# A change to a kernel

A Trainium2 kernel in raw Bass. Each change is traced through the code before it is run; then its result is given, and at the end why.

## The inputs

From the reference program:

~~~python
kernel_name = 'mk_conv_seq_d4_conv_nhwc256_r2_e030a0'
~~~

The reference program's inputs, by name, type and shape:

~~~text
x: float32 [4, 64, 128, 128]
L0_conv_w1: float32 [16, 64]
L0_conv_bn1_gamma: float32 [16]
L0_conv_bn1_beta: float32 [16]
L0_conv_bn1_mean: float32 [16]
L0_conv_bn1_var: float32 [16]
L0_conv_x_min: float32 [16, 4]
L0_conv_x_max: float32 [16, 4]
L0_conv_y_min: float32 [16, 4]
L0_conv_y_max: float32 [16, 4]
L0_conv_bn2_gamma: float32 [64]
L0_conv_bn2_beta: float32 [64]
L0_conv_bn2_mean: float32 [64]
L0_conv_bn2_var: float32 [64]
L1_conv_ln1_w: float32 [4, 64]
L1_conv_ln1_b: float32 [4, 64]
L1_conv_ln2_w: float32 [4, 64]
L1_conv_ln2_b: float32 [4, 64]
L1_conv_w1: float32 [4, 2, 64, 64]
L1_conv_w2: float32 [4, 2, 64, 64]
L1_conv_b1: float32 [4, 2, 64]
L1_conv_b2: float32 [4, 2, 64]
L1_conv_mlp_w1: float32 [4, 64, 256]
L1_conv_mlp_b1: float32 [4, 256]
L1_conv_mlp_w2: float32 [4, 256, 64]
L1_conv_mlp_b2: float32 [4, 64]
L2_conv_w1: float32 [16, 64]
L2_conv_bn1_gamma: float32 [16]
L2_conv_bn1_beta: float32 [16]
L2_conv_bn1_mean: float32 [16]
L2_conv_bn1_var: float32 [16]
L2_conv_x_min: float32 [16, 4]
L2_conv_x_max: float32 [16, 4]
L2_conv_y_min: float32 [16, 4]
L2_conv_y_max: float32 [16, 4]
L2_conv_bn2_gamma: float32 [64]
L2_conv_bn2_beta: float32 [64]
L2_conv_bn2_mean: float32 [64]
L2_conv_bn2_var: float32 [64]
L3_conv_w1: float32 [16, 64]
L3_conv_bn1_gamma: float32 [16]
L3_conv_bn1_beta: float32 [16]
L3_conv_bn1_mean: float32 [16]
L3_conv_bn1_var: float32 [16]
L3_conv_x_min: float32 [16, 4]
L3_conv_x_max: float32 [16, 4]
L3_conv_y_min: float32 [16, 4]
L3_conv_y_max: float32 [16, 4]
L3_conv_bn2_gamma: float32 [64]
L3_conv_bn2_beta: float32 [64]
L3_conv_bn2_mean: float32 [64]
L3_conv_bn2_var: float32 [64]
~~~

## The kernel

This version passes the check below. Parts that the changes do not touch are left out, as marked.

~~~python
from contextlib import ExitStack
import numpy as np
import concourse.bass as bass
from concourse import mybir
F32 = mybir.dt.float32
F16 = mybir.dt.float16
I32 = mybir.dt.int32
ALU = mybir.AluOpType
ACT = mybir.ActivationFunctionType
AX = mybir.AxisListType
P = 128
B, C = 4, 64
NB = 4
K = C // NB
HALF = P // 2
L = 4
HID = 256
HC = HID // P
KW = P // 2 + 1
THR = 0.01
BANK = 512
UNITS = 4 * B
RING = 8
# ... lines 24 to 30 stand in the diff
    n = np.arange(P)
    out = np.zeros((N_CONST, P, P))
    out[DELTA] = n[None, :] - n[:, None]
    out[DELTA_Z] = n[None, :] - z_rows()[:, None]
# ... lines 35 to 40 stand in the diff
    out[IDFT_W][0] = 1 / P
    out[IDFT_W][HALF] = np.cos(turn[HALF]) / P
    out[IDFT_W][HALF + 1:] = -2 * np.sin(turn[1:HALF]) / P
    for h in range(2):
        out[CENTRE][h * C:(h + 1) * C, h * C:(h + 1) * C] = np.eye(C) - 1 / C
    return out.astype(np.float32)
def chain(eng, sem, count, ins):
    count[0] += 1
    ins.then_inc(sem, 1)
    eng.wait_ge(sem, count[0])
def clear(nc, sems):
    nums = sorted(s.num for s in sems)
    starts = [n for n in nums if n - 1 not in nums]
    for a in starts:
        b = a
        while b in nums:
            b += 1
        nc.gpsimd.sem_clear(range(a, b))
def box_layer(nc, layer, const, w, turns, src, dst, zd, s_par, s_z_out):
    tag = f"box{layer}"
    par_before, z_before = layer * 16 * N_PAR, layer * 16 * UNITS // 4
    with ExitStack() as ctx:
        def sb(name, shape):
            return ctx.enter_context(nc.sbuf_tensor(f"{tag}_{name}", shape, F32))
        def psum(name):
            return ctx.enter_context(nc.psum_tensor(f"{tag}_{name}", [P, BANK], F32))
        def sem(name):
            return ctx.enter_context(nc.semaphore(f"{tag}_{name}"))
        banks = [psum(f"bank{i}") for i in range(8)]
        z_banks = (3, 4, 6, 7)
        delta, ident = sb("delta", [P, 2, P]), sb("ident", [P, P])
# ... lines 72 to 92 left out
        s_par1, s_var1, s_sqrt1, s_w1, s_bias1 = (sem(x) for x in ("par1", "var1", "sqrt1", "w1", "bias1"))
        s_par_c = sem("par_c")
        s_step, s_sqrt, s_var = (sem(x) for x in ("step", "sqrt", "var"))
        s_unit = [sem(f"unit{i}") for i in range(RING)]
        s_z_mm, s_z_dve, s_z_act = sem("z_mm"), sem("z_dve"), sem("z_act")
        s_z_first = [sem(f"z_first{b}") for b in range(B)]
        s_z_ld, s_x_ld = [sem(f"z_ld{i}") for i in range(3)], [sem(f"x_ld{i}") for i in range(3)]
        s_raw, s_clip, s_taps, s_bn2 = sem("raw"), sem("clip"), sem("taps"), sem("bn2")
        s_f1, s_h1, s_f2, s_pre, s_sum, s_relu = (sem(n) for n in ("f1", "h1", "f2", "pre", "sum", "relu"))
        s_out = [sem(f"out{i}") for i in range(4)]
# ... lines 103 to 116 left out
        def run(eng, group):
            group(0)
            with eng.Fori(1, GROUPS_K - 2) as i:
# ... lines 120 to 122 left out
        with nc.Block() as block:
            @block.sync
            def _(sp):
                def load_unit(t):
                    b, j = divmod(t, B)
                    if t >= RING:
                        sp.wait_ge(s_z_mm, t - RING + 1)
                    for h in range(2):
                        sp.dma_start(xc[h * C:(h + 1) * C, t % RING, :].rearrange("c (p q) -> c p q", q=P),
                                     src["half"](b, h)[:, j * U_ROWS:(j + 1) * U_ROWS, :]).then_inc(s_unit[t % RING], 16)
                def load_x(k, u):
                    for b in range(B):
                        sp.dma_start(x[:, u, b], src["pcq"](b)[:, bass.ds(k * NB, NB), :]).then_inc(s_x_ld[u], 16)
                def load_z(k, u):
                    sp.dma_start(z[:, u], zd[:, k].rearrange("b p q -> p b q")).then_inc(s_z_ld[u], 16)
                with nc.allow_non_contiguous_dma("small parameters"):
                    for i, n in enumerate(("bn1_gamma", "bn1_var")):
                        sp.dma_start(bn1r[:, i, :], bc(w[n])).then_inc(s_par1, 16)
                    for h in range(2):
                        sp.dma_start(w1t[h * C:(h + 1) * C, :], w["w1"].rearrange("k c -> c k")).then_inc(s_par1, 16)
# ... lines 143 to 146 left out
                    for b in range(B):
                        if b == B - 1:
                            load_x(1, 1)
                        for i in range(4):
                            sp.wait_ge(s_z_out[i], z_before + 16 * (b + 1))
                        sp.dma_start(z[:, 0, b, :], zd[b, 0]).then_inc(s_z_first[b], 16)
# ... lines 153 to 155 left out
                def group(i):
                    for l in range(steps(i)):
                        u, b = divmod(l, B)
                        if b == 0 and not (is_first_group(i) and u == 0) and not beyond(i, u + 2):
                            sp.wait_ge(s_sum, i * GROUP_STEPS + l)
                            load_z(i * 3 + u + 2, (u + 2) % 3)
                            load_x(i * 3 + u + 2, (u + 2) % 3)
                        sp.wait_ge(s_relu, i * GROUP_STEPS + l + 1)
                        sp.dma_start(dst(b)[:, bass.ds((i * 3 + u) * NB, NB), :], o[:, l % 4]).then_inc(s_out[l % 4], 16)
                run(sp, group)
                for i in range(4):
                    sp.wait_ge(s_out[i], 16 * (K * B // 4))
            @block.gpsimd
            def _(pool):
                par = [(bn2[:, i, :], bc(w[n])) for i, n in enumerate(("bn2_gamma", "bn2_beta", "bn2_mean", "bn2_var"))]
                for ax, names in enumerate((("p_max", "p_min"), ("q_max", "q_min"))):
                    for m, n in enumerate(names):
                        par.append((edges[:, ax, m, :], bc(w[n].rearrange("k n -> (k n)"))))
                par += [(delta[:, 0, :], const[DELTA_Z]), (delta[:, 1, :], const[DELTA]), (ident[:], const[IDENT])]
# ... lines 175 to 177 left out
                def store_unit(t):
                    b, part = divmod(t, UNITS // B)
                    pool.wait_ge((s_z_dve, s_z_act)[t % 2], t // 2 + 1)
                    to = zd[b].rearrange("k (t j r) q -> t j k (r q)", t=UNITS // B, j=2 * U_CHUNKS)[part]
                    pool.dma_start(to, zs[:, t % 4, :]).then_inc(s_z_out[t % 4], 16)
                def make_raw(i, u):
                    if not is_first_group(i):
                        pool.wait_ge(s_taps, i * 3 + u - 2)
                    for axis in range(2):
                        e = edges[:, axis, :, bass.ds((i * 3 + u) * NB, NB)]
                        d = delta[:, axis, None, None, :].broadcast_to([P, 2, NB, P])
                        ins = nc.gpsimd.tensor_tensor(raw[:, u, 2 * axis:2 * axis + 2], d,
                                                      e[:, :, :, None].broadcast_to([P, 2, NB, P]), ALU.add)
                    ins.then_inc(s_raw, 1)
# ... lines 192 to 206 left out
            def _(dve):
                n = [0]
                V = nc.vector
                def make_taps(i, u, part):
# ... lines 211 to 215 left out
                    elif part == 1:
# ... lines 217 to 220 left out
                        V.tensor_tensor(taps[:, u].rearrange("p a n i -> p a (n i)"), r[:, :, 0], r[:, :, 1],
                                        ALU.subtract).then_inc(s_taps, 1)
                dve.wait_ge(s_par1, 16 * 4)
                V.memset(w1bd[:], 0.0)
                V.tensor_scalar(inv1[:], bn1r[:, 1, :], BN1_EPS, None, ALU.add).then_inc(s_var1, 1)
# ... lines 226 to 228 left out
                for h in range(2):
                    V.tensor_tensor(w1bd[h * C:(h + 1) * C, h * K:(h + 1) * K], w1t[h * C:(h + 1) * C, :],
                                    inv1[h * C:(h + 1) * C, :], ALU.mult).then_inc(s_w1, 1)
                dve.wait_ge(s_par_c, 16 * 4)
                V.tensor_scalar(inv1c[:], bn1c[:, 0:1], BN1_EPS, None, ALU.add).then_inc(s_var, 1)
# ... lines 234 to 237 left out
                V.tensor_tensor(bias1[:, 1:2], bn1c[:, 3:4], bias1[:, 0:1], ALU.subtract).then_inc(s_bias1, 1)
                def second_bn():
                    dve.wait_ge(s_par, par_before + 16 * N_PAR)
                    V.tensor_scalar(t2[:, 0, :], bn2[:, 3, :], BN2_EPS, None, ALU.add).then_inc(s_var, 1)
# ... lines 242 to 251 left out
                    V.tensor_tensor(scale2, t2[:, 0, :], t2[:, 2, :], ALU.mult).then_inc(s_bn2, 1)
# ... lines 253 to 270 left out
                def group(i):
                    for l in range(steps(i)):
# ... lines 273 to 278 left out
                        V.tensor_tensor(summed[:, l % 2], pre[:, l % 2], res, ALU.add).then_inc(s_sum, 1)
# ... lines 280 to 284 left out
            def _(act):
# ... lines 286 to 303 left out
                def second_bn(i, l):
# ... lines 305 to 309 left out
                    for n in range(NB):
                        ins = nc.scalar.activation(pre[:, l % 2, n], banks[2 + l % 3][:, n * P:(n + 1) * P], ACT.Relu,
                                                   bias=affine_k[:, u, 1, n:n + 1], scale=affine_k[:, u, 0, n:n + 1])
                    ins.then_inc(s_pre, 1)
                def group(i):
                    for l in range(steps(i)):
# ... lines 316 to 319 left out
                        nc.scalar.activation(half1[:, l % 2], banks[l % 2].rearrange("p (n i) -> p n i", n=NB),
                                             ACT.Copy).then_inc(s_h1, 1)
# ... lines 322 to 328 left out
            def _(pe):
                pe.wait_ge(s_w1, 2)
                for t in range(UNITS):
# ... lines 332 to 334 left out
                    for j in range(U_CHUNKS):
                        mm = nc.tensor.matmul(banks[z_banks[t % 4]][j * 2 * K:(j + 1) * 2 * K, :], w1bd[:],
                                              xc[:, t % RING, j * BANK:(j + 1) * BANK], start=True, stop=True)
                    mm.then_inc(s_z_mm, 1)
# ... lines 339 to 351 left out
                def second(i, l):
# ... lines 353 to 358 left out
                    if turns:
                        for j in range(NB):
                            nc.tensor.transpose(banks[5 + l % 3][:, j * P:(j + 1) * P], x[:, u, b, j, :], ident[:])
                    pe.wait_ge(s_h1, i * GROUP_STEPS + l + 1)
                    for j in range(NB):
                        h, t = half1[:, l % 2, j, :], taps[:, u, 1, j, :]
                        mm = nc.tensor.matmul(banks[2 + l % 3][:, j * P:(j + 1) * P], t if turns else h,
                                              h if turns else t, start=True, stop=True)
                    mm.then_inc(s_f2, 1)
# ... lines 368 to 375 left out
        clear(nc, [s_par1, s_par_c, s_var1, s_sqrt1, s_w1, s_bias1, s_step, s_sqrt, s_var, s_z_mm, s_z_dve, s_z_act]
# ... lines 377 to 385 left out
GROUPS = C // 4
HB = 8
BLOCKS = P // HB
STRIP = 2
SH = HB * STRIP
STRIPS = BLOCKS // STRIP
LOADS = 4
POOL_SHARE = 24
# ... lines 394 to 396 left out
RSQRT_GUESS = 0x5F3759DF
# ... lines 398 to 403 left out
def root_step(nc, dve, step, n, view, j):
    V = nc.vector
    total, total_sq, v, r, mean = (view(q) for q in range(5))
    if j:
        dve.wait_ge(step, n[0])
    if j == 0:
        V.tensor_scalar(mean, total, 1.0 / C, None, ALU.mult)
        ins = V.scalar_tensor_tensor(out=v, in0=total, scalar=-1.0 / (C * C), in1=total, op0=ALU.mult, op1=ALU.mult)
    elif j == 1:
        ins = V.scalar_tensor_tensor(out=v, in0=total_sq, scalar=1.0 / C, in1=v, op0=ALU.mult, op1=ALU.add)
    elif j == 2:
        ins = V.tensor_scalar(v, v, 0.0, LN_EPS, ALU.max, ALU.add)
    elif j == 3:
        ins = V.tensor_scalar(r.bitcast(I32), v.bitcast(I32), 1, None, ALU.logical_shift_right)
    elif j == 4:
        ins = V.tensor_scalar(r.bitcast(I32), r.bitcast(I32), -1.0, float(RSQRT_GUESS), ALU.mult, ALU.add)
    elif j % 3 == 2:
        ins = V.tensor_tensor(total, r, r, ALU.mult)
    elif j % 3 == 0:
        ins = V.scalar_tensor_tensor(out=total, in0=total, scalar=-0.5, in1=v, op0=ALU.mult, op1=ALU.mult)
    else:
        ins = V.scalar_tensor_tensor(out=r, in0=total, scalar=1.5, in1=r, op0=ALU.add, op1=ALU.mult)
    n[0] += 1
    return ins.then_inc(step, 1)
def inverse_std(nc, dve, step, n, view, between={}):
    for j in range(ROOT_STEPS):
        root_step(nc, dve, step, n, view, j)
        if j in between:
            between[j]()
    dve.wait_ge(step, n[0])
# ... lines 434 to 439 left out
def afno_layers(nc, const, w, src, dst):
    with ExitStack() as ctx:
        def sb(name, shape, dtype=F32):
            return ctx.enter_context(nc.sbuf_tensor(f"a_{name}", shape, dtype))
        def sem(name):
            s = ctx.enter_context(nc.semaphore(f"a_{name}"))
            sems.append(s)
            return s
        sems = []
        bank = [ctx.enter_context(nc.psum_tensor(f"a_bank{i}", [P, BANK], F32)) for i in range(8)]
        x = sb("x", [P, C, P])
        y = sb("y", [P, C, P])
        m1 = y
        m2 = sb("m2", [P, C, P])
        m2_flat = m2[:].rearrange("p c h -> p (c h)")
# ... lines 455 to 462 stand in the diff
        mag = sb("mag", [P, 2, 4, 2, C])
        top = sb("top", [P, 2, 4, C])
        im = sb("im", [P, 2, 4, C])
        xc = sb("xc", [P, 2, C, HB])
        y2 = sb("y2", [P, 2, HB, C])
        y2s = sb("y2s", [P, 2, HB, 2, C], F16)
        yc = sb("yc", [P, 2, HB * P], F16)
        squares = iy
# ... lines 471 to 478 stand in the diff
        ln1 = sb("ln1", [P, 2])
        ln2 = sb("ln2", [P, 2])
        up, up_s = sb("up", [P, HID]), sb("up_s", [P, HID])
        up_w = sb("up_w", [P, 2, HID], F16)
        ident16 = sb("ident16", [P, P], F16)
        up_b = sb("up_b", [P, 2 * HC])
        down = sb("down", [P, HC, C])
        down_b = sb("down_b", [P, 1])
        s_part, s_store = [sem(f"part{i}") for i in range(LOADS)], [sem(f"store{i}") for i in range(LOADS)]
# ... lines 488 to 494 stand in the diff
        s_zero = sem("zero")
        s_fw, s_g_dve, s_g_act = sem("fw"), sem("g_dve"), sem("g_act")
        s_fh, s_xf, s_mix1, s_o1, s_mix2, s_o2 = (sem(n) for n in ("fh", "xf", "mix1", "o1", "mix2", "o2"))
        s_mag, s_top, s_masked, s_m = sem("mag"), sem("top"), sem("masked"), sem("m")
        s_ih, s_iy = sem("ih"), [sem("iy_dve"), sem("iy_act")]
        s_iw, s_x = sem("iw"), sem("x")
        s_mean, s_root, s_xc, s_high = sem("mean"), sem("root"), sem("xc"), sem("high")
# ... lines 502 to 507 stand in the diff
            eng.wait_ge(s_y2, i + 1)
# ... lines 509 to 531 stand in the diff
                    for i, cs in enumerate(parts):
                        act.wait_ge(s_part[i], 16)
                        nc.scalar.activation(squares[:, cs, :], y[:, cs, :], ACT.Square).then_inc(s_squares, 1)
                    for i in (0, 1):
                        act.wait_ge(s_store[i], 16)
                        nc.scalar.activation(x[:, parts[i], :], y[:, parts[i], :], ACT.Copy).then_inc(s_copied[i], 1)
                @block.gpsimd
                def _(pool):
                    for i in (2, 3):
                        pool.wait_ge(s_part[i], 16)
                        pool.wait_ge(s_store[i], 16)
# ... lines 543 to 551 stand in the diff
                    for i in range(first, GROUPS):
                        if i % (GROUPS // LOADS) == 0:
                            pe.wait_ge(s_part[i * LOADS // GROUPS], 16)
                        mm = nc.tensor.matmul(bank[0][:], ident[:], y[:, 4 * i:4 * i + 4, :].rearrange("p c h -> p (c h)"),
                                              start=i == first, stop=i == last)
                    mm.then_inc(s_pe_sums, 1)
                @block.vector
                def _(dve):
                    n = [0]
                    V = nc.vector
                    dve.wait_ge(s_part[0], 16)
                    V.tensor_reduce(whole[:, 0, :], y[:, parts[0], :].rearrange("p c h -> p h c"), AX.X, ALU.add
                                    ).then_inc(s_sums, 1)
                    for i, cs in enumerate(parts):
                        dve.wait_ge(s_squares, i + 1)
                        V.tensor_reduce(sums[:, :, i], squares[:, cs, :].rearrange("p c h -> p h c"), AX.X, ALU.add
                                        ).then_inc(s_sums, 1)
                    dve.wait_ge(s_pe_sums, 1)
                    chain(dve, s_step, n, V.tensor_reduce(whole[:, 2, :], four(bank[0][:]).rearrange("p a h -> p h a"),
                                                          AX.X, ALU.add))
                    dve.wait_ge(s_sums, LOADS + 1)
                    V.tensor_tensor(whole[:, 0, :], whole[:, 0, :], whole[:, 2, :], ALU.add)
# ... lines 574 to 584 stand in the diff
            with nc.Block() as block:
                @block.sync
                def _(sp):
                    with nc.allow_non_contiguous_dma("small weights"):
                        loads = []
                        for t, n in ((mix1, "w1"), (mix2, "w2")):
                            for rows in range(2):
                                for cols in range(2):
                                    loads.append((t[rows * C:(rows + 1) * C, cols * C:(cols + 1) * C],
                                                  w[n][l, (rows + cols) % 2]))
# ... lines 595 to 608 left out
                                          w["mlp_b2"][l].rearrange("(c a) -> c a", a=1)))
                        assert len(loads) == N_WLOAD
                        for o, i in loads:
                            sp.dma_start(o, i).then_inc(s_w, 16)
                    if last:
                        sp.wait_ge(s_ih, GROUPS)
                        for i, cs in enumerate(parts):
                            sp.dma_start(y[:, cs, :], src[(b + 1) % B][:, cs, :]).then_inc(s_part[i], 16)
                        sp.wait_ge(s_res, BLOCKS)
                        for i in STORE_ORDER:
# ... lines 619 to 626 stand in the diff
                        if t < 2:
                            pool.wait_ge(s_mean, t + 1)
                        else:
                            pool.wait_ge(s_root, root_count(1, t))
                        if i >= 2:
                            pool.wait_ge(s_y2, i - 1)
                        mean = stat[:, 4, t % 3, 0, i % STRIP * HB:(i % STRIP + 1) * HB]
                        nc.gpsimd.tensor_tensor(xc[:, i % 2], x[:, :, hs], mean[:, None, :].broadcast_to([P, C, HB]),
# ... lines 635 to 644 stand in the diff
                    for p in range(PAIRS):
                        for i in (2 * p, 2 * p + 1):
                            if 2 <= i + 1 < BLOCKS:
                                low_part(nc.gpsimd, i + 1)
                            if i + 3 < BLOCKS:
                                centre(i + 3)
                        if not last and 3 <= p < STRIPS + 2:
                            next_y(p - 3)
                @block.vector
# ... lines 654 to 660 stand in the diff
                            chain(dve, s_step, n, V.tensor_scalar(mix1[C:P, 0:C], mix1[C:P, 0:C], -1.0, None, ALU.mult))
                            V.tensor_scalar(mix1_s[:], mix1[:], ln1[:, 0:1], None, ALU.mult)
                            chain(dve, s_step, n, V.tensor_scalar(up_s[:], up[:], ln2[:, 0:1], W_SCALE, ALU.mult,
                                                                  ALU.mult))
                            chain(dve, s_step, n, V.tensor_copy(up_w[:, 0, :], up_s[:]))
# ... lines 666 to 674 stand in the diff
                    V.scalar_tensor_tensor(out=mix1_b0[:], in0=bank[5][:, 0:1], scalar=float(P), in1=mix1_b[:],
                                           op0=ALU.mult, op1=ALU.add)
                    V.tensor_tensor(up_b[:, HC:2 * HC], bank[5][:, 1:1 + HC], up_b[:, 0:HC], ALU.add
                                    ).then_inc(s_wready, 1)
                    for t in range(N_CHUNK + 3):
                        if t < N_CHUNK:
                            k = chunk(t)
                            dve.wait_ge(s_fh, t + 1)
                            if t >= 2:
                                dve.wait_ge(s_mix1, t - 1)
                            V.tensor_copy(xf[:, t % 2, 0:k * P], bank[2 + t % 2][:, 0:k * P]).then_inc(s_xf, 1)
                        j = t - 2
                        if 0 <= j < N_CHUNK:
# ... lines 688 to 692 left out
                            V.tensor_tensor(o2[:, j % 2, 0:k].rearrange("p k r c -> p k (r c)"),
                                            four(bank[6 + j % 2][:])[:, 0:k],
                                            mix2_b[:].rearrange("p r c -> p (r c)")[:, None, :
                                            ].broadcast_to([P, k, P]), ALU.add).then_inc(s_o2, 1)
                        j = t - 3
                        if 0 <= j < N_CHUNK:
# ... lines 699 to 704 left out
                            V.scalar_tensor_tensor(
                                out=m1[:, :, col:col + k].rearrange("p c k -> p k c"),
                                in0=top[:, j % 2, 0:k], scalar=THR, in1=o2[:, j % 2, 0:k, 0],
                                op0=ALU.is_gt, op1=ALU.mult)
                            if j >= 2:
                                dve.wait_ge(s_m, j - 1)
                            V.scalar_tensor_tensor(
                                out=im[:, j % 2, 0:k], in0=top[:, j % 2, 0:k], scalar=THR,
                                in1=o2[:, j % 2, 0:k, 1], op0=ALU.is_gt, op1=ALU.mult).then_inc(s_masked, 1)
                    for i in range(0, GROUPS, 2):
                        dve.wait_ge(s_ih, i + 1)
                        V.tensor_copy(iy[:, 4 * i:4 * i + 4, :], four(bank[0][:])).then_inc(s_iy[0], 1)
                    def first_residual(i):
                        xb = x[:, :, i * HB:(i + 1) * HB]
                        dve.wait_ge(s_iw, i + 1)
                        V.tensor_tensor(xb, bank[inverse_bank(i)].rearrange("p (c h) -> p c h", h=HB), xb,
                                        ALU.add).then_inc(s_x, 1)
                    def normalise(i):
# ... lines 723 to 727 left out
                        r = stat[:, 3, t % 3, 0, i % STRIP * HB:(i % STRIP + 1) * HB]
                        V.tensor_tensor(y2[:, i % 2].rearrange("p h c -> p c h"), xc[:, i % 2],
                                        r[:, None, :].broadcast_to([P, C, HB]), ALU.mult).then_inc(s_y2, 1)
                    def second_residual(i):
                        xb = x[:, :, i * HB:(i + 1) * HB].rearrange("p c (q k) -> p k q c", q=2)
                        dve.wait_ge(s_back, i + 1)
                        V.tensor_tensor(xb, bank[1].rearrange("p (k q c) -> p k q c", q=2, c=C), xb, ALU.add
                                        ).then_inc(s_res, 1)
                    def sum_up(kind, t, slot):
                        dve.wait_ge((s_x, s_res)[kind - 1], (t + 1) * STRIP)
                        if kind == 2 and t >= 3:
                            dve.wait_ge(s_y, t - 2)
                        V.tensor_reduce(stat[:, 0, slot, kind - 1], x[:, :, t * SH:(t + 1) * SH].rearrange(
                            "p c h -> p h c"), AX.X, ALU.add)
                    def sum_squares(kind, t, slot, buffer):
                        dve.wait_ge(s_sq[buffer], square_count(kind, t))
                        V.tensor_reduce(stat[:, 1, slot, kind - 1], sq[:, buffer].rearrange("p c h -> p h c"), AX.X,
                                        ALU.add).then_inc(s_sq_read[buffer], 1)
                        dve.wait_ge(s_sq_read[buffer], square_count(kind, t))
                    def mean_ready():
                        dve.wait_ge(s_step, n[0])
# ... lines 749 to 753 left out
                    inverse_std(nc, dve, s_step, n, lambda q: stat[:, q, 0, 0, :],
# ... lines 755 to 762 left out
                    inverse_std(nc, dve, s_step, n, lambda q: stat[:, q, 1, 0, :], {0: mean_ready})
                    dve.sem_inc(s_root, 2)
                    sum_up(1, 2, 2)
                    for p in range(PAIRS):
                        mine = [(kind, t) for kind, t in ((1, p + 2), (2, p - 2))
                                if 0 <= t < STRIPS and kind in kinds_taken]
                        slot = (p + 2) % 3
                        kinds = slice(mine[0][0] - 1, mine[-1][0]) if mine else None
                        def root(lo, hi):
                            for j in range(lo, hi):
                                if mine:
                                    root_step(nc, dve, s_step, n, lambda q: stat[:, q, slot, kinds, :], j)
                        for odd in range(2):
# ... lines 776 to 782 left out
                            else:
                                for kind, t in mine:
# ... lines 785 to 788 left out
                            root(9, 11) if odd else root(1, 3)
                            if i + AHEAD < BLOCKS:
                                first_residual(i + AHEAD)
                            root(11, ROOT_STEPS) if odd else root(3, 5)
                        if mine:
                            dve.wait_ge(s_step, n[0])
                            dve.sem_inc(s_root, 1)
                        for kind, t in ((1, p + 3), (2, p - 1)):
                            if 0 <= t < STRIPS and kind in kinds_taken:
# ... lines 798 to 812 stand in the diff
                        if j < N_CHUNK:
                            cols = chunk(j) * P
                            act.wait_ge(s_mix1, j + 1)
                            if j >= 2:
                                act.wait_ge(s_mix2, j - 1)
                            first = 0
                            if j == 0:
                                A(o1[:, 0, 0:1], bank[4][:, 0:1], ACT.Relu, bias=mix1_b0[:])
                                first = 1
                            A(o1[:, j % 2, first:cols], bank[4 + j % 2][:, first:cols], ACT.Relu, bias=mix1_b[:]
                              ).then_inc(s_o1, 1)
                        j = t - 2
                        if 0 <= j < N_CHUNK:
# ... lines 826 to 829 left out
                            A(mag[:, j % 2, 0:k], o2[:, j % 2, 0:k], ACT.Abs).then_inc(s_mag, 1)
                        j = t - 3
                        if 0 <= j < N_CHUNK:
                            k, col = chunk(j), 4 * j
                            act.wait_ge(s_masked, j + 1)
                            ins = A(m2[:, :, col:col + k].rearrange("p c k -> p k c"), im[:, j % 2, 0:k],
                                    ACT.Copy, scale=-1.0)
                            if j < N_CHUNK - 1:
                                lo = 1 if j == 0 else 0
                                to = slice(HALF + col + lo, HALF + col + 4)
                                A(m1[:, :, to].rearrange("p c k -> p k c"), im[:, j % 2, lo:4], ACT.Copy)
                                ins = A(m2[:, :, to], m1[:, :, col + lo:col + 4], ACT.Copy)
                            ins.then_inc(s_m, 1)
                    for i in range(1, GROUPS, 2):
                        act.wait_ge(s_ih, i + 1)
                        A(iy[:, 4 * i:4 * i + 4, :], four(bank[1][:]), ACT.Copy).then_inc(s_iy[1], 1)
                    def square(kind, t, buffer):
# ... lines 847 to 849 left out
                        A(sq[:, buffer], x[:, :, t * SH:(t + 1) * SH], ACT.Square).then_inc(s_sq[buffer], 1)
                    def transposed(i):
# ... lines 852 to 854 left out
                        A(yc[:, i % 2, :], bank[2][:].bitcast(F16), ACT.Copy).then_inc(s_yc, 1)
                    def high_part(i):
# ... lines 857 to 859 left out
                        A(y2s[:, i % 2, :, 0, :], y2[:, i % 2], ACT.Copy).then_inc(s_high, 1)
# ... lines 861 to 866 left out
                    for i in range(2 * PAIRS):
                        if i < BLOCKS:
                            for j in range(4):
# ... lines 870 to 872 left out
                                A(hidden[:, i % 2, j, :], bank[4 + j][:], ACT.Gelu, scale=1.0 / W_SCALE,
# ... lines 874 to 878 left out
                        if 0 <= i - 1 < BLOCKS:
                            act.wait_ge(s_down, i)
                            if i >= 3:
                                act.wait_ge(s_back, i - 2)
                            A(delta[:, (i - 1) % 2, :], bank[3][:], ACT.Identity, bias=down_b[:]
                              ).then_inc(s_delta, 1)
                        if i % 2:
                            for kind, t in ((1, i // 2 + 3), (2, i // 2 - 1)):
                                if 0 <= t < STRIPS and kind in kinds_taken:
                                    square(kind, t, kind - 1)
                @block.tensor
# ... lines 890 to 899 stand in the diff
                    M(bank[7][:, 0:P], centre[:], mix1_s[:], start=True, stop=True)
                    M(bank[5][:, 0:1], mix1[0:C, :], ln1[0:C, 1:2], start=True, stop=True)
                    for j in range(HC):
                        mm = M(bank[5][:, 1 + j:2 + j], up[0:C, j * P:(j + 1) * P], ln2[0:C, 1:2], start=True,
                               stop=True)
                    mm.then_inc(s_wfold, 1)
# ... lines 906 to 922 stand in the diff
                            if j == 0:
                                pe.wait_ge(s_wready, 1)
                            pe.wait_ge(s_xf, j + 1)
                            if j >= 2:
                                pe.wait_ge(s_o1, j - 1)
                            cols = chunk(j) * P
                            M(bank[4 + j % 2][:, 0:cols], mix1_fold[:], xf[:, j % 2, 0:cols], start=True, stop=True
                              ).then_inc(s_mix1, 1)
                        j = i - 2
                        if 0 <= j < N_CHUNK:
# ... lines 933 to 935 left out
                            for k in range(chunk(j)):
                                mm = M(bank[6 + j % 2][:, k * P:(k + 1) * P], o1[:, j % 2, k * P:(k + 1) * P],
                                       mix2[:], start=True, stop=True)
                            mm.then_inc(s_mix2, 1)
                    pe.wait_ge(s_m, N_CHUNK)
                    for i in range(GROUPS):
                        if i >= 2:
                            pe.wait_ge(s_iy[i % 2], i // 2)
                        for c in range(4):
                            to = bank[i % 2][:, c * P:(c + 1) * P]
                            M(to, m1[:, 4 * i + c, :], cos[:], start=True, stop=False)
                            mm = M(to, m2[:, 4 * i + c, :], sin[:], start=False, stop=True)
                        mm.then_inc(s_ih, 1)
                    pe.wait_ge(s_iy[0], GROUPS // 2)
                    pe.wait_ge(s_iy[1], GROUPS // 2)
                    def inverse(i):
                        if i >= AHEAD:
                            pe.wait_ge(s_x, inverse_before(i) + 1)
                        M(bank[inverse_bank(i)][:], idft_w[:], iy[:, :, i * HB:(i + 1) * HB], start=True, stop=True
                          ).then_inc(s_iw, 1)
                    def turn(i):
# ... lines 957 to 959 left out
                        for h in range(HB):
                            mm = nc.tensor.transpose(bank[2][:].bitcast(F16)[:, h * P:(h + 1) * P],
                                                     y2s[:, i % 2, h].rearrange("p r c -> p (r c)"), ident16[:])
                        mm.then_inc(s_tr, 1)
                    def mlp_up(i):
                        pe.wait_ge(s_yc, i + 1)
                        for j in range(4):
# ... lines 967 to 970 left out
                            for part in range(2):
                                mm = M(bank[4 + j][:], up_w[:, part, j % HC * P:(j % HC + 1) * P],
                                       yc[:, i % 2, j // HC * BANK:(j // HC + 1) * BANK], start=part == 0,
                                       stop=part == 1)
                            mm.then_inc(s_up, 1)
                    def mlp_down(i):
# ... lines 977 to 979 left out
                        for j in range(4):
                            chunk, half = divmod(j, 2)
                            mm = M(bank[3][half * C:(half + 1) * C, :], down[:, chunk, :],
                                   hidden[:, i % 2, half * HC + chunk, :], start=chunk == 0, stop=chunk == HC - 1)
                        mm.then_inc(s_down, 1)
                    def turn_back(i):
# ... lines 986 to 989 left out
                        for k in range(HB // 2):
                            mm = nc.tensor.transpose(bank[1][:, k * P:(k + 1) * P],
                                                     delta[:, i % 2, k * P:(k + 1) * P], ident[:])
                        mm.then_inc(s_back, 1)
                    for i in range(AHEAD):
                        inverse(i)
                    turn(0)
                    for i in range(BLOCKS + 2):
# ... lines 998 to 1005 left out
                        if i + 1 < BLOCKS:
                            turn(i + 1)
                        if 1 <= i - 1 < BLOCKS:
                            mlp_down(i - 1)
            clear(nc, sems)
            nc.all_engine_barrier()
        with nc.Block() as block:
            @block.sync
            def _(sp):
                for i, cs in enumerate(parts):
                    sp.dma_start(y[:, cs, :], src[0][:, cs, :]).then_inc(s_part[i], 16)
                    sp.sem_inc(s_store[i], 16)
# ... lines 1018 to 1022 left out
        with nc.Block() as block:
            @block.sync
            def _(sp):
                for i in range(LOADS):
                    sp.wait_ge(s_store[i], 16)
                    sp.wait_ge(s_part[i], 16)
        clear(nc, (*s_part, *s_store))
# ... lines 1030 to 1036 left out
def build(nc, ins, out):
    const = ins["constants"]
    part = {t: {n: ins[f"{t}_{n}"] for n in names} for t, names in LAYER_INPUTS.items()}
# ... lines 1040 to 1043 left out
    x = ins["x"]
    def edges(w, p, q):
        return w | {"p_max": w[p + "_max"], "p_min": w[p + "_min"], "q_max": w[q + "_max"], "q_min": w[q + "_min"]}
    def from_turned(t):
        return {"pcq": lambda b: t[b], "half": lambda b, h: t[b, h * HALF:(h + 1) * HALF].rearrange("w c h -> c w h")}
    with nc.semaphore("par") as s_par, ExitStack() as ctx:
        s_z_out = [ctx.enter_context(nc.semaphore(f"z_out{i}")) for i in range(4)]
        box_layer(nc, 0, const, edges(part["L0_conv"], "x", "y"), True,
                  {"pcq": lambda b: x[b].rearrange("c h w -> h c w"), "half": lambda b, h: x[b, :, h * HALF:(h + 1) * HALF]},
# ... lines 1053 to 1058 left out
def kernel(**inputs):
# ... lines 1060 to 1063 left out
    arrays = {n: np.ascontiguousarray(inputs[n]) for n in names}
# ... lines 1065 to 1071 left out
~~~

## The check

Each version is built for the chip and then run in the instruction-level simulator with its race detector on. The run must end, and the outputs must be finite and agree with the reference within bounds. A version can fail by a data race, a semaphore race, a deadlock, NaN or inf, wrong values, a read of memory that it has not written, or a refusal by the build. The simulator fills memory that was never written with NaN and refuses most reads of bytes that still belong to an earlier tile.

## Change 1, to the kernel above

~~~diff
--- before.py
+++ after.py
@@ -24,7 +24,7 @@
 U_ROWS = HALF // 4
 U_CHUNKS = U_ROWS * P // BANK
 BN1_EPS, BN2_EPS, LN_EPS = 1e-5, 1e-3, 1e-5
-DELTA_Z, DELTA, IDENT, DFT_W, COS, SIN, IDFT_W, CENTRE, N_CONST = range(9)
+DELTA_Z, DELTA, IDENT, DFT_W, DFT_H, COS, SIN, IDFT_W, CENTRE, N_CONST = range(10)
 def z_rows():
     return np.arange(P).reshape(2, UNITS // B, U_CHUNKS, -1).transpose(1, 2, 0, 3).reshape(-1)
 def constants():
@@ -35,6 +35,8 @@
     out[IDENT] = np.eye(P)
     turn = 2 * np.pi * (np.outer(n, n) % P) / P
     out[COS], out[SIN] = np.cos(turn), np.sin(turn)
+    out[DFT_H] = np.cos(turn)
+    out[DFT_H][HALF + 1:] = -np.sin(turn[HALF + 1:])
     out[DFT_W][:, :KW] = np.cos(turn[:, :KW]) / P
     out[DFT_W][:, KW:] = -np.sin(turn[:, 1:KW - 1]) / P
     out[IDFT_W][:HALF] = 2 * np.cos(turn[:HALF]) / P
@@ -455,8 +457,9 @@
         hidden = m2_flat[:, 0:8 * BANK].rearrange("p (r i n) -> p r i n", r=2, i=4)
         delta = m2_flat[:, 8 * BANK:10 * BANK].rearrange("p (r n) -> p r n", r=2)
         sq = m2_flat[:, 10 * BANK:10 * BANK + 2 * C * SH].rearrange("p (k c h) -> p k c h", k=2, c=C)
-        g = sb("g", [P, KW, 3, C])
+        g = sb("g", [P, KW, 2, C])
         iy = g[:].rearrange("p k r c -> p (k r c)")[:, 0:C * P].rearrange("p (c h) -> p c h", c=C)
+        upper = sb("upper", [P, 2, C, SH])
         xf = sb("xf", [P, 2, BANK])
         o1 = sb("o1", [P, 2, BANK])
         o2 = sb("o2", [P, 2, 4, 2, C])
@@ -471,8 +474,8 @@
         sums = sb("sums", [P, P, LOADS])
         whole = sb("whole", [P, 5, P])
         stat = sb("stat", [P, 5, 3, 2, SH])
-        ident, dft_w, cos, sin, idft_w, centre = (sb(n, [P, P]) for n in
-                                                  ("ident", "dft_w", "cos", "sin", "idft_w", "centre"))
+        ident, dft_w, dft_h, cos, sin, idft_w, centre = (
+            sb(n, [P, P]) for n in ("ident", "dft_w", "dft_h", "cos", "sin", "idft_w", "centre"))
         mix1, mix1_s, mix1_fold, mix2 = (sb(n, [P, P]) for n in ("mix1", "mix1_s", "mix1_fold", "mix2"))
         mix1_b, mix1_b0 = sb("mix1_b", [P, 1]), sb("mix1_b0", [P, 1])
         mix2_b = sb("mix2_b", [P, 2, C])
@@ -488,7 +491,7 @@
         sems.clear()
         s_const, s_w, s_sums, s_squares = sem("const"), sem("w"), sem("sums"), sem("squares")
         s_copied = [sem(f"copied{i}") for i in range(LOADS)]
-        s_pe_sums, s_std = sem("pe_sums"), sem("std")
+        s_pe_sums, s_std, s_pool_std = sem("pe_sums"), sem("std"), sem("pool_std")
         s_step = sem("step")
         s_sq, s_sq_read, s_y = [sem("sq0"), sem("sq1")], [sem("sq_read0"), sem("sq_read1")], sem("y")
         s_wscaled, s_wfold, s_wready = sem("wscaled"), sem("wfold"), sem("wready")
@@ -502,6 +505,19 @@
         s_low = [sem("low_dve"), sem("low_pool")]
         s_y2, s_tr, s_yc, s_up, s_hid, s_down, s_delta, s_back, s_res = (
             sem(n) for n in ("y2", "tr", "yc", "up", "hid", "down", "delta", "back", "res"))
+        def four(a):
+            return a.rearrange("p (a b) -> p a b", a=4)
+        def fold(eng, cs, rows, temp):
+            mirrored = slice(P - rows.start, P - rows.stop, -1)
+            eng.tensor_tensor(y[:, cs, rows], y[:, cs, mirrored], temp, ALU.subtract)
+            return eng.tensor_tensor(y[:, cs, mirrored], y[:, cs, mirrored], temp, ALU.add)
+        def copy_spectrum(i, copy, negate):
+            ps, cs = four(bank[i % 4][:]), slice(4 * i, 4 * i + 4)
+            re, im = ps[:, :, 0:KW].rearrange("p c k -> p k c"), ps[:, :, KW:P].rearrange("p c k -> p k c")
+            copy(g[HALF:P, 1:KW - 1, 0, cs], im[HALF:P])
+            negate(g[HALF:P, :, 1, cs], re[HALF:P])
+            copy(g[0:HALF + 1, :, 0, cs], re[0:HALF + 1])
+            return copy(g[0:HALF + 1, 1:KW - 1, 1, cs], im[0:HALF + 1])
         def wait_low(eng, i):
             eng.wait_ge(s_low[i >= 2], i + 1 if i < 2 else i - 1)
         def low_part(eng, i):
@@ -509,23 +525,31 @@
             eng.wait_ge(s_high, i + 1)
             eng.tensor_tensor(y2s[:, i % 2, :, 1, :], y2[:, i % 2], y2s[:, i % 2, :, 0, :], ALU.subtract
                               ).then_inc(s_low[i >= 2], 1)
-        def four(a):
-            return a.rearrange("p (a b) -> p a b", a=4)
         with nc.Block() as block:
             @block.sync
             def _(sp):
-                for t, i in ((ident, IDENT), (dft_w, DFT_W), (cos, COS), (sin, SIN), (idft_w, IDFT_W), (centre, CENTRE)):
+                for t, i in ((ident, IDENT), (dft_w, DFT_W), (dft_h, DFT_H), (cos, COS), (sin, SIN),
+                             (idft_w, IDFT_W), (centre, CENTRE)):
                     sp.dma_start(t[:], const[i]).then_inc(s_const, 16)
-                sp.wait_ge(s_const, 16 * 6)
+                sp.wait_ge(s_const, 16 * 7)
             @block.vector
             def _(dve):
-                dve.wait_ge(s_const, 16 * 6)
+                dve.wait_ge(s_const, 16 * 7)
                 nc.vector.tensor_copy(ident16[:], ident[:])
         clear(nc, (s_const,))
         nc.all_engine_barrier()
         parts = [slice(i * C // LOADS, (i + 1) * C // LOADS) for i in range(LOADS)]
         STORE_ORDER = (2, 3, 0, 1)
         def image_in():
+            lower, higher = slice(0, HALF + 1), slice(HALF + 1, P)
+            def normalised(eng, cs):
+                for rows, to in ((lower, y), (higher, squares)):
+                    ins = eng.tensor_tensor(
+                        to[:, cs, rows], x[:, cs, rows],
+                        whole[:, 3, None, rows].broadcast_to([P, cs.stop - cs.start, rows.stop - rows.start]), ALU.mult)
+                return ins
+            def fold_image(eng, cs):
+                fold(eng, cs, higher, squares[:, cs, higher])
             with nc.Block() as block:
                 @block.scalar
                 def _(act):
@@ -543,9 +567,9 @@
                         nc.gpsimd.tensor_copy(x[:, parts[i], :], y[:, parts[i], :]).then_inc(s_copied[i], 1)
                     pool.wait_ge(s_std, 1)
                     pool.wait_ge(s_copied[3], 1)
-                    cs = slice(C - POOL_SHARE, C)
-                    nc.gpsimd.tensor_tensor(y[:, cs, :], x[:, cs, :],
-                                            whole[:, 3, None, :].broadcast_to([P, POOL_SHARE, P]), ALU.mult)
+                    normalised(nc.gpsimd, slice(C - POOL_SHARE, C)).then_inc(s_pool_std, 1)
+                    pool.wait_ge(s_pool_std, 1)
+                    fold_image(nc.gpsimd, slice(C - POOL_SHARE, C))
                 @block.tensor
                 def _(pe):
                     first, last = GROUPS // LOADS, GROUPS - 1
@@ -574,11 +598,12 @@
                     chain(dve, s_step, n, V.tensor_reduce(whole[:, 1, :], sums[:], AX.X, ALU.add))
                     inverse_std(nc, dve, s_step, n, lambda q: whole[:, q, :])
                     dve.sem_inc(s_std, 1)
-                    for i, cs in enumerate((parts[0], parts[1], slice(C // 2, C - POOL_SHARE))):
+                    mine = slice(0, C - POOL_SHARE)
+                    for i in range(3):
                         dve.wait_ge(s_copied[i], 1)
-                        V.tensor_tensor(y[:, cs, :], x[:, cs, :],
-                                        whole[:, 3, None, :].broadcast_to([P, cs.stop - cs.start, P]), ALU.mult)
-            clear(nc, (*s_part, *s_store, *s_copied, s_squares, s_sums, s_pe_sums, s_std, s_step))
+                    chain(dve, s_step, n, normalised(V, mine))
+                    fold_image(V, mine)
+            clear(nc, (*s_part, *s_store, *s_copied, s_squares, s_sums, s_pe_sums, s_std, s_pool_std, s_step))
             nc.all_engine_barrier()
         def afno_block(l, last):
             kinds_taken = (1,) if last else (1, 2)
@@ -619,8 +644,11 @@
                             sp.dma_start(dst[b][:, parts[i], :], x[:, parts[i], :]).then_inc(s_store[i], 16)
                 @block.gpsimd
                 def _(pool):
-                    nc.gpsimd.memset(g[:, 0, 1, :], 0.0)
-                    nc.gpsimd.memset(g[:, KW - 1, 1, :], 0.0).then_inc(s_zero, 1)
+                    nc.gpsimd.memset(g[0:HALF, 0:KW:KW - 1, 1, :], 0.0)
+                    nc.gpsimd.memset(g[HALF:P, 0:KW:KW - 1, 0, :], 0.0).then_inc(s_zero, 1)
+                    pool.wait_ge(s_g_dve, GROUPS // 2)
+                    pool.wait_ge(s_g_act, GROUPS // 2)
+                    nc.gpsimd.memset(g[HALF:HALF + 1, 0:KW:KW - 1, 1, :], 0.0).then_inc(s_zero, 1)
                     pool.wait_ge(s_w, 16 * N_WLOAD)
                     def centre(i):
                         hs, t = slice(i * HB, (i + 1) * HB), i // STRIP
@@ -635,10 +663,18 @@
                                                 ALU.subtract).then_inc(s_xc, 1)
                     def next_y(t):
                         hs = slice(t * SH, (t + 1) * SH)
+                        std = stat[:, 3, (t + 1) % 3, 1, :][:, None, :]
                         pool.wait_ge(s_root, root_count(2, t))
-                        nc.gpsimd.tensor_tensor(y[:, :, hs], x[:, :, hs],
-                                                stat[:, 3, (t + 1) % 3, 1, :][:, None, :].broadcast_to([P, C, SH]),
-                                                ALU.mult).then_inc(s_y, 1)
+                        to = y[:, :, hs] if t < STRIPS // 2 else upper[:, t % 2]
+                        if t == STRIPS // 2:
+                            nc.gpsimd.tensor_tensor(y[:, :, HALF:HALF + 1], x[:, :, HALF:HALF + 1],
+                                                    std[:, :, 0:1].broadcast_to([P, C, 1]), ALU.mult)
+                        nc.gpsimd.tensor_tensor(to, x[:, :, hs], std.broadcast_to([P, C, SH]), ALU.mult
+                                                ).then_inc(s_y, 1)
+                        if t >= STRIPS // 2:
+                            skip = 1 if t == STRIPS // 2 else 0
+                            pool.wait_ge(s_y, t + 1)
+                            fold(nc.gpsimd, slice(0, C), slice(t * SH + skip, (t + 1) * SH), upper[:, t % 2, :, skip:])
                     centre(0)
                     centre(1)
                     centre(2)
@@ -654,7 +690,8 @@
                 def _(dve):
                     n = [0]
                     V = nc.vector
-                    for i in range(GROUPS):
+                    dve.wait_ge(s_zero, 1)
+                    for i in range(0, GROUPS, 2):
                         if i == GROUPS - 2:
                             dve.wait_ge(s_w, 16 * N_WLOAD)
                             V.tensor_scalar(mix2[C:P, 0:C], mix2[C:P, 0:C], -1.0, None, ALU.mult)
@@ -666,9 +703,7 @@
                             V.tensor_tensor(up_w[:, 1, :], up_s[:], up_w[:, 0, :], ALU.subtract
                                             ).then_inc(s_wscaled, 1)
                         dve.wait_ge(s_fw, i + 1)
-                        ps, cs = four(bank[i % 2][:]), slice(4 * i, 4 * i + 4)
-                        V.tensor_copy(g[:, :, 0, cs], ps[:, :, 0:KW].rearrange("p c k -> p k c"))
-                        V.tensor_copy(g[:, 1:KW - 1, 1, cs], ps[:, :, KW:P].rearrange("p c k -> p k c")
+                        copy_spectrum(i, V.tensor_copy, lambda o, a: V.tensor_scalar(o, a, -1.0, None, ALU.mult)
                                       ).then_inc(s_g_dve, 1)
                     dve.wait_ge(s_wfold, 1)
                     V.tensor_copy(mix1_fold[:], bank[7][:, 0:P])
@@ -798,15 +833,19 @@
                                 sum_up(kind, t, (p + 3) % 3)
                     if not last:
                         hs = slice((STRIPS - 1) * SH, P)
-                        V.tensor_tensor(y[:, :, hs], x[:, :, hs], stat[:, 3, STRIPS % 3, 1, :][:, None, :].broadcast_to(
-                            [P, C, SH]), ALU.mult)
+                        dve.wait_ge(s_y, STRIPS - 1)
+                        chain(dve, s_step, n, V.tensor_tensor(
+                            upper[:, 1], x[:, :, hs], stat[:, 3, STRIPS % 3, 1, :][:, None, :].broadcast_to([P, C, SH]),
+                            ALU.mult))
+                        fold(V, slice(0, C), hs, upper[:, 1])
                 @block.scalar
                 def _(act):
                     A = nc.scalar.activation
-                    for i in range(GROUPS):
-                        act.wait_ge(s_g_dve, i + 1)
-                        A(g[:, :, 2, 4 * i:4 * i + 4], g[:, :, 0, 4 * i:4 * i + 4], ACT.Copy, scale=-1.0
-                          ).then_inc(s_g_act, 1)
+                    act.wait_ge(s_zero, 1)
+                    for i in range(1, GROUPS, 2):
+                        act.wait_ge(s_fw, i + 1)
+                        copy_spectrum(i, lambda o, a: A(o, a, ACT.Copy), lambda o, a: A(o, a, ACT.Copy, scale=-1.0)
+                                      ).then_inc(s_g_act, 1)
                     act.wait_ge(s_wready, 1)
                     for t in range(1, N_CHUNK + 3):
                         j = t - 1
@@ -890,10 +929,10 @@
                 def _(pe):
                     M = nc.tensor.matmul
                     for i in range(GROUPS):
-                        if i >= 2:
-                            pe.wait_ge(s_g_dve, i - 1)
+                        if i >= 4:
+                            pe.wait_ge((s_g_dve, s_g_act)[i % 2], i // 2 - 1)
                         for c in range(4):
-                            mm = M(bank[i % 2][:, c * P:(c + 1) * P], y[:, 4 * i + c, :], dft_w[:], start=True,
+                            mm = M(bank[i % 4][:, c * P:(c + 1) * P], y[:, 4 * i + c, :], dft_w[:], start=True,
                                    stop=True)
                         mm.then_inc(s_fw, 1)
                     pe.wait_ge(s_wscaled, 1)
@@ -906,17 +945,15 @@
                     for i in range(N_CHUNK + 2):
                         if i < N_CHUNK:
                             if i == 0:
-                                pe.wait_ge(s_g_dve, GROUPS)
-                                pe.wait_ge(s_g_act, GROUPS)
-                                pe.wait_ge(s_zero, 1)
+                                pe.wait_ge(s_g_dve, GROUPS // 2)
+                                pe.wait_ge(s_g_act, GROUPS // 2)
+                                pe.wait_ge(s_zero, 2)
                             if i >= 2:
                                 pe.wait_ge(s_xf, i - 1)
                             for k in range(chunk(i)):
                                 kw = 4 * i + k
-                                to = bank[2 + i % 2][:, k * P:(k + 1) * P]
-                                M(to, g[:, kw, 0:2, :].rearrange("p r c -> p (r c)"), cos[:], start=True, stop=False)
-                                mm = M(to, g[:, kw, 1:3, :].rearrange("p r c -> p (r c)"), sin[:], start=False,
-                                       stop=True)
+                                mm = M(bank[2 + i % 2][:, k * P:(k + 1) * P],
+                                       g[:, kw].rearrange("p r c -> p (r c)"), dft_h[:], start=True, stop=True)
                             mm.then_inc(s_fh, 1)
                         j = i - 1
                         if 0 <= j < N_CHUNK:
~~~

### Trace

1. The diff in order.
- Constants: `DFT_H` is added and `N_CONST` becomes 9. Row n of `dft_h` is cos for n ≤ 64 and -sin above.
- Buffers: `g` shrinks from 3 slots to 2, `upper` [P,2,64,16] and `dft_h` are new, and so is semaphore `s_pool_std`.
- Helpers: `fold` and `copy_spectrum` are new, and `four` moves up. The constant load count goes to 7.
- `image_in`: normalise in two pieces, then fold.
- Block, pool: three memsets of `g`; `next_y` uses `upper` and folds.
- Block, DVE and ACT: even and odd spectrum groups, and the last strip folds on DVE.
- Block, PE: banks `i % 4`, new waits, one matmul per kw.

2. Space and names. `g` loses 65*64*4 = 16640 B per partition. `upper` adds 8192 and `dft_h` 512, so the total falls. `iy` needs 8192 floats and `g` has 65*128 = 8320, so the view fits. Seven DMAs of 16 meet `16 * 7`. `four` is defined before `copy_spectrum` is called.

3. Are the mirrored slices right? For rows 65..127 the slice is (63, 0, -1), 63 elements, pairing 65 with 63 and 127 with 1. Strip t=4 with skip 1 has rows 65..79 and slice (63, 48, -1), 15 elements; temp `upper[:, 0, :, 1:]` has 15. Strip t=5: rows 80..95, mirror 48..33. Strip t=7: rows 112..127, slice (16, 0, -1), 16 elements. No stop goes below zero. The patterns have a negative free-dim step, and the Trainium skill counts step ±1 as an ordinary vector pattern.

4. Is the algebra that of the DFT? After the fold, row k ≤ 63 holds y_k + y_(128-k), and row 128-k holds y_k - y_(128-k); rows 0 and 64 stay plain. The needed real part is re·cos + im·sin. The sine part pairs to d_im·sin(k), and `-np.sin(turn[128-k])` equals +sin(k). Upper rows hold im in slot 0. The imaginary part is im·cos - re·sin, and upper rows hold -re in slot 1. Row 64 must carry (re, im) with cos; `out[DFT_H][HALF + 1:]` leaves row 64 at cos. The values agree.

5. Is every byte of `g` written correctly? Upper slot 0: kw 1..63 from `im[HALF:P]`, kw 0 and 64 by the memset over 64..127. Upper slot 1: all kw by negate. Lower slot 0: all kw. Lower slot 1: kw 1..63 by copy, ends by the memset over 0..63. Partition 64: the upper writes come first, then the copies over 0:65 replace slot 0 everywhere and slot 1 at kw 1..63. Slot 1 at kw 0 and 64 still has -re there, and the third memset clears it after `s_g_dve` 8 and `s_g_act` 8. PE waits `s_zero` 2 before reading. Nothing is left over.

6. Same-engine overwrite on partition 64: the first two instructions start at partition 64 and the third at 0. The Trainium skill says ScalarE and VectorE queues are strict FIFO, and models a vector instruction as held when its start quadrant differs from the previous output's. Here it moves from quadrant 2 to 0, so the third DVE write follows the others. On ACT only FIFO order covers the two copies. These are write-after-write pairs; neither instruction reads the other's result. A detector stricter than the queue would be a residual risk.

7. Do the zero memsets race with the copies? DVE and ACT both begin with `wait_ge(s_zero, 1)`, and the increment sits on the second memset. The second increment cannot come before both engines have finished their groups, so the wait for 1 has one possible increment. Pool waits for 8 and 8, while DVE's last even group 14 waits only on `s_w` loads from sync, on its own `s_step` counts and on `s_fw`. No cycle forms.

8. PSUM rotation. PE writes groups 0..3 into banks 0..3 with no wait. i=4: `s_g_dve` ≥ 1, group 0 drained from bank 0. i=5: `s_g_act` ≥ 1, group 1 from bank 1. i=10: `s_g_dve` ≥ 4, group 6 from bank 2. i=15: `s_g_act` ≥ 6, the sixth odd group, 11, from bank 3. DVE reads only banks 0 and 2 and ACT only 1 and 3, so they never collide. Banks 2 and 3 are reused for `s_fh` after waits for 8 and 8. Weight folding uses banks 7 and 5.

9. The single matmul per kw: stationary `g[:, kw]` is 128x128, moving `dft_h`, `start=True, stop=True`. Output is still (r c) by kh, as the xf copy expects. `iy` overwrites `g` only after `s_ih`, which follows `s_m` and all these matmuls.

10. `image_in`. Pool waits `s_std`, which follows the DVE reductions that consumed `squares` and the PE sums that read `y`. ACT copies guard `y` through `s_copied`: DVE channels 0..39 touch parts 0, 1, 2 and `range(3)` waits for all. Pool channels 40..63 are parts 2 and 3, copied by pool itself. The fold reads both pieces; pool waits `s_pool_std` 1, DVE waits through `chain`. Channels split at 40, so the engines are disjoint. In `fold` the first op reads the mirrored rows and the second rewrites them in place, index for index: write-after-read in one queue. On Pool each core keeps its own 16 partitions.

11. `next_y` on Pool runs t=0..6. t<4 writes `y` rows 0..63; t=4 also writes row 64. Before each fold, `wait_ge(s_y, t + 1)` covers the multiply and every earlier strip. The fold of t=4 writes rows 49..63 and 65..79. Does reusing `upper[:, 0]` at t=6 hurt t=4's fold? No: `wait_ge(s_y, 6)` at t=5 covers t=5's multiply and every earlier strip, t=4's fold included, before t=6 writes `upper[:, 0]`. The stat slot is released at `s_y` t-2 after the multiply, and the row-64 multiply comes before it.

12. The last strip on DVE: `wait_ge(s_y, 7)` is reached by t=6. Could t=5's fold still read `upper[:, 1]`? A Pool instruction completes when all eight cores have finished, and each core reaches t=6's multiply only after its share of t=5's fold. So it is closed. t=6's fold may run beside DVE: it touches rows 96..111, 17..32 and `upper[:, 0]`; DVE touches 112..127, 1..16 and `upper[:, 1]`. y[16] was written at t=1, inside `s_y`. The multiply before the fold is chained. Both final folds carry no semaphore, but `clear` with `all_engine_barrier` follows the Block before PE reads `y`.

13. Weighing. No certain fault appears in the printed lines. The riskiest access is DVE's write of `upper[:, 1]` beside Pool's folds, closed by `dve.wait_ge(s_y, STRIPS - 1)`. Next is the partition 64 overwrite, closed by queue order and the third memset. The forecast is a pass, with some doubt over how overlapping writes in one queue are judged.

Verdict before the run: it passes the check (chance of passing: 82 in 100).

### Result

The version failed with a data race.

~~~text
RaceCondition: Single-core race (core 0)
WRITE(a_g) without proper synchronization with prior op WRITE(a_g) which is DVE instruction #234, but this WRITE is only synchronized with DVE instructions through #233.
Prior Instruction I-2473 : DVE TensorCopy wait:S[a_fw]>=1 out=[dt.float32@a_g_set+532608:[[8320, 64], [128, 63], [1, 4]]] in=[dt.float32@a_bank0_set+32833:[[512, 64], [1, 63], [128, 4]]] 
Current Instruction I-2475 : DVE TensorCopy out=[dt.float32@a_g_set:[[8320, 65], [128, 65], [1, 4]]] in=[dt.float32@a_bank0_set:[[512, 65], [1, 65], [128, 4]]] 
~~~

## Trying a fix

Step 6 saw this overlap but took queue order as enough. I-2473 is the first copy of `copy_spectrum` for group 0: offset 532608 = 64*8320 + 128, so `g[HALF:P, 1:KW - 1, 0, cs]`. I-2475 is the third instruction, `g[0:HALF + 1, :, 0, cs]`, which ends on partition 64. Both write slot 0 there for kw 1..63, and no wait covers DVE #234. The new `copy_spectrum` set it off; its fourth instruction overlaps the negate in slot 1 likewise, and ACT runs the same four for odd groups. A completion wait is needed between the upper and lower pairs on each engine. Putting it inside the helper mends all four overlaps and keeps the partition starts 64 and 0. DVE has `s_step`; ACT needs its own semaphore.

~~~diff
--- before.py
+++ after.py
@@ -493,4 +493,5 @@
         s_copied = [sem(f"copied{i}") for i in range(LOADS)]
         s_pe_sums, s_std, s_pool_std = sem("pe_sums"), sem("std"), sem("pool_std")
+        s_act_step = sem("act_step")
         s_step = sem("step")
         s_sq, s_sq_read, s_y = [sem("sq0"), sem("sq1")], [sem("sq_read0"), sem("sq_read1")], sem("y")
@@ -512,9 +513,9 @@
             eng.tensor_tensor(y[:, cs, rows], y[:, cs, mirrored], temp, ALU.subtract)
             return eng.tensor_tensor(y[:, cs, mirrored], y[:, cs, mirrored], temp, ALU.add)
-        def copy_spectrum(i, copy, negate):
+        def copy_spectrum(i, eng, step, count, copy, negate):
             ps, cs = four(bank[i % 4][:]), slice(4 * i, 4 * i + 4)
             re, im = ps[:, :, 0:KW].rearrange("p c k -> p k c"), ps[:, :, KW:P].rearrange("p c k -> p k c")
             copy(g[HALF:P, 1:KW - 1, 0, cs], im[HALF:P])
-            negate(g[HALF:P, :, 1, cs], re[HALF:P])
+            chain(eng, step, count, negate(g[HALF:P, :, 1, cs], re[HALF:P]))
             copy(g[0:HALF + 1, :, 0, cs], re[0:HALF + 1])
             return copy(g[0:HALF + 1, 1:KW - 1, 1, cs], im[0:HALF + 1])
@@ -704,5 +705,6 @@
                                             ).then_inc(s_wscaled, 1)
                         dve.wait_ge(s_fw, i + 1)
-                        copy_spectrum(i, V.tensor_copy, lambda o, a: V.tensor_scalar(o, a, -1.0, None, ALU.mult)
+                        copy_spectrum(i, dve, s_step, n, V.tensor_copy,
+                                      lambda o, a: V.tensor_scalar(o, a, -1.0, None, ALU.mult)
                                       ).then_inc(s_g_dve, 1)
                     dve.wait_ge(s_wfold, 1)
@@ -842,8 +844,10 @@
                 def _(act):
                     A = nc.scalar.activation
+                    act_steps = [0]
                     act.wait_ge(s_zero, 1)
                     for i in range(1, GROUPS, 2):
                         act.wait_ge(s_fw, i + 1)
-                        copy_spectrum(i, lambda o, a: A(o, a, ACT.Copy), lambda o, a: A(o, a, ACT.Copy, scale=-1.0)
+                        copy_spectrum(i, act, s_act_step, act_steps, lambda o, a: A(o, a, ACT.Copy),
+                                      lambda o, a: A(o, a, ACT.Copy, scale=-1.0)
                                       ).then_inc(s_g_act, 1)
                     act.wait_ge(s_wready, 1)
~~~

The wait on the negate's completion also covers the copy before it, so both lower copies follow both upper writes. DVE adds eight counts through the shared list `n`, so later `s_step` waits stay aligned; the ACT count restarts with each block, whose `clear(nc, sems)` includes the new semaphore. Left-out lines could depend on `s_step`, and a second fault may hide in the folds, where a write follows a read in one queue. The pass is likelier. Chance of passing: 83 in 100.

The patched version passed the check.

The run confirms that a completion wait between the upper and lower pairs satisfies the check; the patched version was not run on a chip. The patch cures the fault for the check by adding a real wait, which by the code and the pages a chip did not need for the reported DVE pair. It gives up only issuing each group's lower copies before the upper writes have completed, and leaves the rest of the change standing. No run tested the `s_act_step` hunk alone, so its need is not proven. The printed lines show no further place to mend.

## Why change 1 failed

The message supplies the rule for this case: two overlapping DVE writes to one SBUF tensor need proper synchronization, here a completion wait, and queue order does not count. It does not reach every engine: the printed accumulating matmuls of the `s_ih` loop write one PSUM slice twice with no wait between them, and the patched version passes with them. Before the change the DVE copies wrote slots 0 and 1 and ACT wrote slot 2, so those copies wrote no byte of `g` twice within a block. For the reported pair the Trainium skill's VectorE page, in what it calls a model, holds the later write because its start quadrant changes. That model does not cover ACT.

On a chip. Only the checker objects to this; by the code and the pages no harm to the result on a chip follows (not run).

The trace in hindsight. Step 6 drew the wrong conclusion. It found the exact overlap, then let it stand with "These are write-after-write pairs; neither instruction reads the other's result" and "the third DVE write follows the others". Neither sentence is false, but they do not show that the checker credits queue order or the held rule for two writes, and step 6 left a stricter detector as "a residual risk". Step 13 then wrongly called the overwrite "closed by queue order and the third memset" and kept only "some doubt over how overlapping writes in one queue are judged".

The printed code gave a signal: dependent instructions on one engine, where one reads what the other wrote, are fenced elsewhere, as with `chain(...)` around the `up_s` scaling and the waits in `root_step`. `copy_spectrum` had no wait between its four instructions.

Step 5 rested on the same order when it said "the upper writes come first". Step 3 also cited step ±1 as general legality, while the skill gives it as a condition for the 2x_1P mode; the patched version keeps those negative steps and builds.

To carry over. When a change splits an SBUF write into several instructions on one engine, intersect their ranges. If any partition and column is written twice, look for a semaphore wait or an explicit drain between the two writes. The run shows that this checker does not accept queue order for such a pair on DVE; no run shows how it judges the ACT pair alone.
